# SBUF placement: large tiles moved to a common 512-byte phase, small index tiles moved behind the big ones, unused LayerNorm scratch and one index tile dropped

A Trainium2 kernel in raw Bass, reviewed for correctness before it was run.

## The reference

~~~python
import numpy as np
import jax
import jax.numpy as jnp
def _softmax(x, axis=-1):
    return jax.nn.softmax(x, axis=axis)
def _gelu(x):
    return jax.nn.gelu(x, approximate=True)
def _silu(x):
    return jax.nn.silu(x)
def _sigmoid(x):
    return jax.nn.sigmoid(x)
def _layernorm(x, axis=-1, eps=1e-05):
    m = jnp.mean(x, axis=axis, keepdims=True)
    v = jnp.var(x, axis=axis, keepdims=True)
    return (x - m) / jnp.sqrt(v + eps)
def _scatter_add(tgt, idx, src, axis=0):
    return tgt.at[idx].add(src)
def _segment_sum(src, seg, n):
    return jax.ops.segment_sum(src, seg, n)
kernel_name = 'mk_decoder_postln_d1_seqx_r4_6032bb'
def setup_inputs(seed: int=0):
    np.random.seed(seed)
    _w = jnp.asarray
    def _rec_inputs():
        import jax
        import jax.numpy as jnp
        _rk = jax.random.key(seed)
        x = -0.000125 + 0.9999 * jax.random.normal(jax.random.fold_in(_rk, 1), (4, 512, 512), jnp.float32)
        _lenS = 512 - jax.random.randint(jax.random.fold_in(_rk, 7), (4,), 0, max(1, 512 // 4) + 1, jnp.int32)
        _lenS2 = 512 - jax.random.randint(jax.random.fold_in(_rk, 8), (4,), 0, max(1, 512 // 4) + 1, jnp.int32)
        itok_BxS_13_99985 = jax.random.randint(jax.random.fold_in(_rk, 11), (4, 512), 13, 99986, jnp.int32)
        _ctx_2048P = jax.random.normal(jax.random.fold_in(_rk, 12), (4, 16, 512), jnp.float32)
        _ctx_2048c = jax.random.dirichlet(jax.random.fold_in(_rk, 512), 0.3 * jnp.ones((16,), jnp.float32), (4, 512))
        _ctx_2048t = jnp.einsum('bsk,bkd->bsd', _ctx_2048c, _ctx_2048P)
        _ctx_2048t = _ctx_2048t * jax.lax.rsqrt(jnp.mean(jnp.square(_ctx_2048t)) + 1e-12) * 0.953939
        ctx_2048 = 6.82029e-06 + 0.0200006 * (_ctx_2048t + 0.3 * jax.random.normal(jax.random.fold_in(_rk, 612), (4, 512, 512), jnp.float32))
        return (x, itok_BxS_13_99985, ctx_2048)
    x, itok_BxS_13_99985, ctx_2048 = _rec_inputs()
    def _L0_attn_setup():
        import jax, jax.numpy as jnp
        import numpy as np
        HEADS = 16
        key = jax.random.key(seed)
        ks = jax.random.split(key, 5)
        B, T, D = (2, 512, 512)
        s = 0.02
        return {'x': jax.random.normal(ks[0], (B, T, D), dtype=jnp.float32), 'Wq': jax.random.normal(ks[1], (D, D), dtype=jnp.float32) * s, 'Wk': jax.random.normal(ks[2], (D, D), dtype=jnp.float32) * s, 'Wv': jax.random.normal(ks[3], (D, D), dtype=jnp.float32) * s, 'Wo': jax.random.normal(ks[4], (D, D), dtype=jnp.float32) * s}
    _L0_attn_all = _L0_attn_setup()
    _L0_attn_in = {k: v for k, v in _L0_attn_all.items() if k in ('Wq', 'Wk', 'Wv', 'Wo')}
    del _L0_attn_all
    def _L0_xattn_setup():
        import jax, jax.numpy as jnp
        import numpy as np
        B, S, D = (4, 1024, 512)
        E = 4
        F = 2048 // E
        VOCAB = 25000
        key = jax.random.key(seed)
        k1, k2, k3, k4, k5 = jax.random.split(key, 5)
        hidden_states = jax.random.normal(k1, (B, S, D), dtype=jnp.float32)
        token_ids = jax.random.randint(k2, (B, S), 0, VOCAB, dtype=jnp.int64)
        Wg = jax.random.normal(k3, (E, F, D), dtype=jnp.float32) * 0.02
        Wu = jax.random.normal(k4, (E, F, D), dtype=jnp.float32) * 0.02
        Wd = jax.random.normal(k5, (E, D, F), dtype=jnp.float32) * 0.02
        return {'hidden_states': hidden_states, 'token_ids': token_ids, 'Wg': Wg, 'Wu': Wu, 'Wd': Wd}
    _L0_xattn_all = _L0_xattn_setup()
    _L0_xattn_in = {k: v for k, v in _L0_xattn_all.items() if k in ()}
    del _L0_xattn_all
    def _L0_ffn_setup():
        import jax, jax.numpy as jnp
        import numpy as np
        def _sparsify_2to4(h):
            B, S, I = h.shape
            g = h.reshape(B, S, I // 4, 4)
            a = jnp.abs(g)
            _, idx = jax.lax.top_k(a, 2)
            pos = jnp.arange(4)
            mask = (pos == idx[..., 0:1]) | (pos == idx[..., 1:2])
            return (g * mask.astype(g.dtype)).reshape(B, S, I)
        key = jax.random.key(seed)
        k1, k2, k3, k4 = jax.random.split(key, 4)
        B, S, H, I = (4, 512, 512, 2048)
        x = jax.random.normal(k1, (B, S, H), dtype=jnp.float32)
        w_gate = jax.random.normal(k2, (H, I), dtype=jnp.float32) / np.sqrt(H)
        w_up = jax.random.normal(k3, (H, I), dtype=jnp.float32) / np.sqrt(H)
        w_down = jax.random.normal(k4, (I, H), dtype=jnp.float32) / np.sqrt(I)
        return {'x': x, 'w_gate': w_gate, 'w_up': w_up, 'w_down': w_down}
    _L0_ffn_all = _L0_ffn_setup()
    _L0_ffn_in = {k: v for k, v in _L0_ffn_all.items() if k in ('w_gate', 'w_up', 'w_down')}
    del _L0_ffn_all
    return {'x': x, 'itok_BxS_13_99985': itok_BxS_13_99985, 'ctx_2048': ctx_2048, 'L0_attn_Wq': _L0_attn_in['Wq'], 'L0_attn_Wk': _L0_attn_in['Wk'], 'L0_attn_Wv': _L0_attn_in['Wv'], 'L0_attn_Wo': _L0_attn_in['Wo'], 'L0_ffn_w_gate': _L0_ffn_in['w_gate'], 'L0_ffn_w_up': _L0_ffn_in['w_up'], 'L0_ffn_w_down': _L0_ffn_in['w_down']}
def reference(x, itok_BxS_13_99985, ctx_2048, L0_attn_Wq, L0_attn_Wk, L0_attn_Wv, L0_attn_Wo, L0_ffn_w_gate, L0_ffn_w_up, L0_ffn_w_down):
    import jax
    import jax.numpy as jnp
    def _L0_attn_ref(x, Wq, Wk, Wv, Wo):
        import jax, jax.numpy as jnp
        import numpy as np
        HEADS = 16
        B, T, _ = x.shape
        H = HEADS
        Dh = Wq.shape[1] // H
        q = (x @ Wq).reshape(B, T, H, Dh)
        k = (x @ Wk).reshape(B, T, H, Dh)
        v = (x @ Wv).reshape(B, T, H, Dh)
        scores = jnp.einsum('bthd,bshd->bhts', q, k)
        mask = jnp.tril(jnp.ones((T, T), dtype=scores.dtype))
        scores = scores * mask
        attn = jax.nn.softmax(scores / T ** 0.5, axis=-1)
        out = jnp.einsum('bhts,bshd->bthd', attn, v).reshape(B, T, H * Dh)
        return out @ Wo
    def _L0_xattn_ref(hidden_states, token_ids, Wg, Wu, Wd):
        import jax, jax.numpy as jnp
        import numpy as np
        B, S, D = (4, 1024, 512)
        E = 4
        F = 2048 // E
        VOCAB = 25000
        tokens_per_expert = VOCAB // E
        tid = jnp.clip(token_ids, 0, VOCAB - 1)
        expert_ids = jnp.minimum(tid // tokens_per_expert, E - 1)
        out = jnp.zeros_like(hidden_states)
        for e in range(E):
            g = jax.nn.silu(jnp.einsum('bsd,fd->bsf', hidden_states, Wg[e]))
            u = jnp.einsum('bsd,fd->bsf', hidden_states, Wu[e])
            y = jnp.einsum('bsf,df->bsd', g * u, Wd[e])
            out = jnp.where((expert_ids == e)[..., None], y, out)
        return out
    def _L0_ffn_ref(x, w_gate, w_up, w_down):
        import jax, jax.numpy as jnp
        import numpy as np
        def _sparsify_2to4(h):
            B, S, I = h.shape
            g = h.reshape(B, S, I // 4, 4)
            a = jnp.abs(g)
            _, idx = jax.lax.top_k(a, 2)
            pos = jnp.arange(4)
            mask = (pos == idx[..., 0:1]) | (pos == idx[..., 1:2])
            return (g * mask.astype(g.dtype)).reshape(B, S, I)
        h = jax.nn.silu(jnp.einsum('bsh,hi->bsi', x, w_gate)) * jnp.einsum('bsh,hi->bsi', x, w_up)
        h_sparse = _sparsify_2to4(h)
        return jnp.einsum('bsi,ih->bsh', h_sparse, w_down)
    x = _layernorm(x + _L0_attn_ref(x, L0_attn_Wq, L0_attn_Wk, L0_attn_Wv, L0_attn_Wo), axis=-1)
    x = _layernorm(x + _L0_xattn_ref(x, itok_BxS_13_99985, ctx_2048, ctx_2048, ctx_2048), axis=-1)
    x = _layernorm(x + _L0_ffn_ref(x, L0_ffn_w_gate, L0_ffn_w_up, L0_ffn_w_down), axis=-1)
    return x
_drawn_inputs = setup_inputs
def setup_inputs(seed=0):
    import zlib
    import numpy as np
    out = dict(_drawn_inputs(seed))
    spreads = {}
    factors = {'L0_attn_Wq': 8.0, 'L0_attn_Wk': 8.0, 'L0_attn_Wv': 3.335, 'L0_attn_Wo': 3.335}
    for name, (base, spread) in spreads.items():
        noise = np.random.default_rng([zlib.crc32(name.encode()), seed]).standard_normal(out[name].shape)
        drawn = base * np.exp(spread * noise) if base else spread * noise
        out[name] = jnp.asarray(drawn.astype(out[name].dtype))
    for name, factor in factors.items():
        out[name] = (out[name] * factor).astype(out[name].dtype)
    return out
~~~

## The kernel before

This version passed the check below.

Parts that the change does not touch are left out, as marked.

~~~python
from contextlib import ExitStack
import concourse.bass as bass
from concourse import mybir
F32 = mybir.dt.float32
F32R = mybir.dt.float32r
BF16 = mybir.dt.bfloat16
F16 = mybir.dt.float16
I32 = mybir.dt.int32
ALU = mybir.AluOpType
ACT = mybir.ActivationFunctionType
AX = mybir.AxisListType
P = 128
HEADS = 16
EPS = 1e-5
NEG = -3.0e38
def wait_apart(eng, passed, waits):
    for sem, value in waits:
        eng.wait_ge(sem, value)
    eng.sem_inc(passed, 1)
def matmul3(pe, out, a, b, steps, first=0, last=None):
    chain = [(k, i, j) for k in range(steps) for i, j in ((0, 0), (0, 1), (1, 0))]
    last = len(chain) if last is None else last
    for n in range(first, last):
        k, i, j = chain[n]
        ins = pe.matmul(out, a(k, i), b(k, j), start=(n == 0), stop=(n == len(chain) - 1))
    return ins
def attention(nc, w_dram, w_split, stacks, ident, idx_all, x_t, x_raw, s_xraw, x_rows,
              sorted_rows, s_sc, route, context, scratch, B, T, D):
    KT = D // P
    NB = T // P
    HD = D // HEADS
    SLOTS = P // HD
    HPT = P // HD
    NM = D // P
    UPH = NB - 1
    UPM = HPT * UPH
    UPB = NM * UPM
    AHEAD_S, AHEAD_MAX, AHEAD_HI, AHEAD_LO, AHEAD_V = 3, 2, -1, -1, -2
    RP = 4
    scale = 1.0 / float(T) ** 0.5
    wh, wl = w_split
    with ExitStack() as ctx:
        def sb(name, shape, dt):
            return ctx.enter_context(nc.sbuf_tensor(name, shape, dt))
        def sem(name):
            return ctx.enter_context(nc.semaphore(name))
        x_turned = x_raw[:, :].rearrange("p (k t) -> p k t", k=KT)
        x_res = x_raw[:, :].rearrange("p (r d) -> p r d", r=NB)
        x_hl = [sb("x_hi", [P, KT, T], F32R), sb("x_lo", [P, KT, T], F32R)]
        qk_hl = [[sb(f"{n}_{h}", [P, T], F32R) for h in ("hi", "lo")] for n in "qk"]
        stack_all = stacks[:, 0:4 * HPT * T].rearrange("p (s i h t) -> p s i h t", s=2, i=2, h=HPT)
        stack = [[stack_all[:, side, i] for i in range(2)] for side in range(2)]
        V0, V1, V2, ONE, VW = HD, 2 * HD, 0, 3 * HD, 3 * HD + 2
        v3 = sb("v3", [P, NB, HEADS, VW], BF16)
        v_rest = [sb(f"v_rest{i}", [P, D], F32) for i in range(2)]
        v_tail = sb("v_tail", [P, NB - 1, D], F32)
        probs = [sb(f"probs{i}", [P, T], F32) for i in range(RP)]
        pt_hi = [sb(f"pt_hi{i}", [P, T], F16) for i in range(RP)]
        pt_lo = [sb(f"pt_lo{i}", [P, T], F16) for i in range(RP)]
        o_raw = sb("o_raw", [P, NB, HEADS, HD], F32)
        o_part = [sb(f"o_part{i}", [P, NB, VW], F32) for i in range(2)]
        o_tmp = [sb(f"o_tmp{i}", [P, NB - 1, HPT, HD], F32) for i in range(2)]
        ot_hl = [[sb(f"ot_{h}{i}", [P, KT, P], F32R) for i in range(2)] for h in ("hi", "lo")]
        mask = sb("mask", [P, T], F32)
        minus_one = sb("minus_one", [P, 1], F32)
        eps = sb("ln1_eps", [P, 1], F32)
        ones_bf = sb("ones_bf", [P, P], BF16)
        smax = sb("smax", [P, NB, HEADS], F32)
        nmax = sb("nmax", [P, NB, HEADS], F32)
        rsum = sb("rsum", [P, NB, HEADS], F32)
        c_up = sb("c_up", [P, NB, HEADS], F32)
        n_up = sb("n_up", [P, NB, HEADS], F32)
        den = sb("den", [P, NB, HEADS], F32)
        den2 = sb("den2", [P, NB, HEADS], F32)
        rinv = sb("rinv", [P, NB, HEADS], F32)
        z = [sb(f"z{i}", [P, D], F32) for i in range(NB)]
        s_pad = sem("s_pad")
        def quarters(t):
            return t.rearrange("p (k n) -> p k n", k=KT)
        head, rest = slice(0, P), slice(P, D)
        v_raw = [probs[k][:, :] for k in range(KT)]
        wo_raw = [z[k][:, :] for k in range(KT)]
        qk_raw = [quarters(z[0][:, :]), quarters(z[1][:, :]),
                  quarters(o_raw[:, 0:NB - 1, :, :].rearrange("p r h d -> p (r h d)")),
                  quarters(v_tail[:, :, :].rearrange("p r d -> p (r d)"))]
        s_x0 = [sem(f"s_x0{k}") for k in range(KT)]
# ... lines 87 to 94 left out
        issued = sb("issued", [P, 1], F32)
        ln = LayerNorm(nc, ctx, "ln1", D)
        bank = [ctx.enter_context(nc.psum_tensor(f"bank{i}", [P, 512], F32)) for i in range(8)]
        S, TP, OB, PJ = bank[0:3], bank[3:5], bank[5:7], bank[7]
        VB, OT, WB = bank[0:4], bank[5:7], (bank[4], bank[7])
        SF = [(bank[3], bank[5], bank[6])] + [(bank[3],) * 3] * (B - 1)
        SR, TR, OR = len(S), len(TP), len(OB)
# ... lines 102 to 154 left out
        G_AHEAD = 4
# ... lines 156 to 158 left out
        LAST_ROW_AT = 2
        SPLIT_FROM, SPLIT_TO = 21, 30
        LAST = B - 1
        LB = (PJ, S[0], S[1], S[2])
        turn_at = {25: 0, 33: 1, 46: 2}
        MOST, ALL = 3 * (KT - 1), 3 * KT
# ... lines 165 to 171 left out
        ALONE = HEADS - 1
        def sum_parts(eng, side, b, c):
            part = [o_part[c % 2][:, :, i:i + HD] for i in (V0, V1, V2)]
            n = 3 * (b if side else b * ALONE + c)
            eng.wait_ge(s_oe, b * HEADS + c + 1)
            eng.tensor_tensor(part[1], part[1], part[2], ALU.add).then_inc(s_os[side], 1)
            eng.tensor_copy(rsum[:, :, c:c + 1], o_part[c % 2][:, :, ONE:ONE + 1]).then_inc(s_os[side], 1)
            eng.wait_ge(s_os[side], PRIMED + n + 1)
            eng.tensor_tensor(o_raw[:, :, c, :], part[0], part[1], ALU.add).then_inc(s_os[side], 1)
        def norm_heads(eng, side, b, m):
            per_batch = (NM - 1, 1)[side]
# ... lines 183 to 211 left out
        PRIMED = 1
# ... lines 213 to 217 left out
        NCONST = 6 + NB
        @block.gpsimd
        def _(pool):
# ... lines 221 to 224 left out
            def v_last(b, j):
                pool.wait_ge(s_v1, b * NB + j + 1)
                pool.tensor_tensor(v3[:, j, :, V2:V2 + HD], v_rest[j % 2][:, :].rearrange("p (h d) -> p h d", d=HD),
                                   v3[:, j, :, V1:V1 + HD], ALU.subtract).then_inc(s_v2, 1)
            pool.sem_inc(s_os[0], PRIMED)
            pool.sem_inc(s_os[1], PRIMED)
# ... lines 231 to 295 left out
        def _(sp):
# ... lines 297 to 304 left out
            def stack_in(b, g):
# ... lines 306 to 309 left out
                for slot, half in enumerate(order):
                    sp.dma_start(stack[side][m % 2][slot * HD:(slot + 1) * HD, :, :].bitcast(F32),
                                 scratch[side][half].rearrange("(h r) t -> r h t", r=HD)).then_inc(s_st[side], 16)
            def stack_up(b, g):
                halves_out(b, g)
# ... lines 315 to 358 left out
        def _(pe):
# ... lines 360 to 394 left out
            def values(b, u):
                m, h, rows = units[u]
                c = m * HPT + h
                if u % UPH == 0 and c >= OR:
                    pe.wait_ge(s_oe, b * HEADS + c - OR + 1)
                pe.wait_ge(s_lo, b * UPB + u + 1)
                for r, place in places_of(rows)[0]:
# ... lines 402 to 407 left out
                ins.then_inc(s_pv, 1)
            def v_product(j, fresh=False, steps=range(KT)):
                for k0 in steps:
                    if fresh:
# ... lines 412 to 525 left out
        def _(act):
# ... lines 527 to 532 left out
            def exps(b, u):
# ... lines 534 to 536 left out
                if u >= RP:
                    act.wait_ge(s_T, b * UPB + u - RP + 1)
                for r, at in places_of(rows)[0]:
                    ins = act.activation(probs[u % RP][:, at:at + cols(r)], S[u % SR][:, at:at + cols(r)], ACT.Exp,
                                         bias=nmax[:, r, c:c + 1])
                ins.then_inc(s_e, 1)
            def hi(b, u):
                n = places_of(units[u][2])[1]
                act.wait_ge(s_T, b * UPB + u + 1)
                if u >= RP:
                    act.wait_ge(s_pv, b * UPB + u - RP + 1)
                act.activation(pt_hi[u % RP][:, 0:n], TP[u % TR][:, 0:n], ACT.Copy).then_inc(s_hi, 1)
            def x_split(b, k):
                if b == 0:
# ... lines 551 to 554 left out
            def v_split(b, blocks):
                for j in blocks:
                    act.wait_ge(s_vp, b * NB + j + 1)
                    act.activation(v3[:, j, :, V0:V0 + HD], VB[j][:, :].rearrange("p (h d) -> p h d", d=HD), ACT.Copy).then_inc(s_v0, 1)
                for j in blocks:
                    act.wait_ge(s_vr, b * NB + j + 1)
# ... lines 561 to 659 left out
        def _(dve):
# ... lines 661 to 676 left out
            def negated(b, u):
                m, h, rows = units[u]
                c = m * HPT + h
                rs = slice(rows[-1], rows[0] + 1, 2) if len(rows) > 1 else slice(rows[0], rows[0] + 1)
                dve.wait_ge(s_mx, (b * HEADS + c) * NB + rows_done[u % UPH])
                if u in x_lo_met and b < LAST:
                    for r in rows:
# ... lines 684 to 688 left out
                else:
                    dve.tensor_scalar(nmax[:, rs, c:c + 1], smax[:, rs, c:c + 1], -1.0, None,
                                      ALU.mult).then_inc(s_nm, 1)
            def lo(b, u):
                n = places_of(units[u][2])[1]
                dve.wait_ge(s_hi, b * UPB + u + 1)
# ... lines 695 to 700 left out
            def v_split(b, blocks):
                for j in blocks:
                    dve.wait_ge(s_v0, b * NB + j + 1)
                    dve.wait_ge(s_v2, b * NB + max(j - 1, 0))
                    dve.tensor_tensor(v_rest[j % 2][:, :].rearrange("p (h d) -> p h d", d=HD),
                                      VB[j][:, :].rearrange("p (h d) -> p h d", d=HD), v3[:, j, :, V0:V0 + HD],
                                      ALU.subtract).then_inc(s_vr, 1)
            def v_above(b, n):
# ... lines 709 to 715 left out
            def turned_lo(b, r):
                dve.wait_ge(s_oth, b * NB + r + 1)
                if r >= 2:
                    dve.wait_ge(s_wo, b * NB + r - 1)
                dve.tensor_tensor(ot_hl[1][r % 2][:, :, :].rearrange("p k t -> p (k t)"), OT[r % 2][:, :],
                                  ot_hl[0][r % 2][:, :, :].rearrange("p k t -> p (k t)").bitcast(F32),
                                  ALU.subtract).then_inc(s_otl, 1)
            def group_lo(m):
# ... lines 724 to 736 left out
            def batch(b, more):
                places = (routing, route.places(dve))[b] if b < 2 else iter(())
                for u in range(0 if b > 0 else -AHEAD_MAX, UPB - AHEAD_LO):
# ... lines 740 to 744 left out
                    if u + AHEAD_LO >= 0:
                        lo(b, u + AHEAD_LO)
                    if fresh:
                        negated(b, u + AHEAD_MAX)
# ... lines 749 to 759 left out
                if not more:
# ... lines 761 to 763 left out
                    for r in range(NB):
                        add_x(b, r)
                        if r > 0:
                            ln.turn_round(dve, ln.shift[:, r - 1, :], b * NB + r - 1, r - 1, ln.s_sh)
                        statistics(b, r)
                    ln.turn_round(dve, None, B * NB - 1, NB - 1, None)
# ... lines 770 to 796 left out
                x_split(0, k)
            qk_lo(1)
            for k in range(KT):
                dve.wait_ge(s_wh, 2 + k + 1)
                dve.tensor_tensor(wl[2][:, k, :], v_raw[k], wh[2][:, k, :].bitcast(F32),
                                  ALU.subtract).then_inc(s_wl, 1)
            split_proj(0, 0)
            qk_lo(2)
            split_proj(0, 1)
            qk_lo(3)
            routing = route.chain(dve, counts[0], counts[1])
            for j in range(NB):
                v_split(0, (j,))
                if j == 0:
                    next(routing)
            next(routing)
            split_proj(0, 2)
            dve.wait_ge(s_const, NCONST)
            for b in range(B):
                batch(b, b < B - 1)
class LayerNorm:
    def __init__(self, nc, ctx, name, D, ring=4):
        self.D = D
        sb = lambda n, shape: ctx.enter_context(nc.sbuf_tensor(f"{name}_{n}", shape, F32))
        self.stats = sb("stats", [P, ring, 6])
        self.mv = sb("mv", [P, ring, 2])
        self.var = sb("var", [P, ring, 1])
        self.r = sb("r", [P, ring, 1])
        self.half = sb("half", [P, 1])
        self.s_half = ctx.enter_context(nc.semaphore(f"{name}_s_half"))
        self.s_passed = [ctx.enter_context(nc.semaphore(f"{name}_s_passed{i}")) for i in range(2)]
        self.s_st = ctx.enter_context(nc.semaphore(f"{name}_s_stats"))
        self.s_mv = ctx.enter_context(nc.semaphore(f"{name}_s_mv"))
        self.s_ve = ctx.enter_context(nc.semaphore(f"{name}_s_ve"))
        self.s_r = ctx.enter_context(nc.semaphore(f"{name}_s_r"))
        self.minus = sb("minus", [P, ring, 1])
        self.shift = sb("moved", [P, ring, 1])
        self.s_nm = ctx.enter_context(nc.semaphore(f"{name}_s_minus"))
        self.s_sh = ctx.enter_context(nc.semaphore(f"{name}_s_sh"))
    def start(self, pool):
        pool.memset(self.half[:, :], -0.5).then_inc(self.s_half, 1)
    def statistics(self, dve, z, s_z, z_count, n, i):
        dve.wait_ge(s_z, z_count)
        dve.bn_stats(self.stats[:, i, :], z[:, :]).then_inc(self.s_st, 1)
        wait_apart(dve, self.s_passed[0], [(self.s_st, n + 1)])
        dve.bn_aggr(self.mv[:, i, :], self.stats[:, i, :]).then_inc(self.s_mv, 1)
    def scale(self, dve, z, out, n, i, s_out):
        dve.wait_ge(self.s_r, n + 1)
        dve.tensor_scalar(out[:, :], z[:, :], self.mv[:, i, 0:1], self.r[:, i, :], ALU.subtract,
                          ALU.mult).then_inc(s_out, 1)
    def root(self, act, eps, n, i):
        act.wait_ge(self.s_mv, n + 1)
        act.activation(self.var[:, i, :], self.mv[:, i, 1:2], ACT.Sqrt, bias=eps).then_inc(self.s_ve, 1)
    def turn_round(self, dve, shift, n, i, s_shift):
        dve.wait_ge(self.s_ve, n + 1)
        dve.reciprocal(self.r[:, i, :], self.var[:, i, :]).then_inc(self.s_r, 1)
        if shift is None:
            return
        dve.wait_ge(self.s_r, n + 1)
        dve.scalar_tensor_tensor(out=shift, in0=self.mv[:, i, 0:1], scalar=-1.0, in1=self.r[:, i, :],
                                 op0=ALU.mult, op1=ALU.mult).then_inc(s_shift, 1)
    def scale_act(self, act, z, out, shift, n, i, s_shift, shift_count, s_out):
        act.wait_ge(s_shift, shift_count)
        act.activation(out, z, ACT.Identity, scale=self.r[:, i, :], bias=shift).then_inc(s_out, 1)
    def rstd(self, pool, n, i, shifted=True):
        wait_apart(pool, self.s_passed[1], [(self.s_mv, n + 1)])
        pool.tensor_scalar(self.var[:, i, :], self.mv[:, i, 1:2], EPS, None, ALU.add).then_inc(self.s_ve, 1)
        if shifted:
            pool.tensor_scalar(self.minus[:, i, :], self.mv[:, i, 0:1], -1.0, None, ALU.mult).then_inc(self.s_nm, 1)
        pool.wait_ge(self.s_ve, n + 1)
        pool.tensor_tensor(self.r[:, i, :], self.var[:, i, :], self.half[:, :], ALU.pow).then_inc(self.s_r, 1)
        if shifted:
            pool.wait_ge(self.s_nm, n + 1)
            pool.wait_ge(self.s_r, n + 1)
            pool.tensor_tensor(self.shift[:, i, :], self.minus[:, i, :], self.r[:, i, :],
                               ALU.mult).then_inc(self.s_sh, 1)
class Route:
    def __init__(self, nc, ctx, tok_src, idx_all, tile_expert, slot_idx, place_idx, N, E, VOCAB):
        NT = N // P
        NS = NT + E - 1
        self.NT, self.NS, self.E, self.per_expert = NT, NS, E, VOCAB // E
        self.N, self.tok_src, self.idx_all, self.tile_expert = N, tok_src, idx_all, tile_expert
        self.slot_idx, self.place_idx = slot_idx, place_idx
        def sb(name, shape, dt=F32):
            return ctx.enter_context(nc.sbuf_tensor(name, shape, dt))
        self.tok = sb("tok_sb", [P, NT], I32)
        self.tok_f = sb("tok_f", [P, NT])
        self.ge = sb("ge", [P, E + 1, NT])
# ... lines 885 to 889 left out
        self.rank = sb("rank", [P, E, NT])
        self.n_pad = sb("n_pad", [P, E], I32)
        self.n_tiles = sb("n_tiles", [P, E], I32)
        self.n_rows = sb("n_rows", [P, E], I32)
        self.rows_f = sb("rows_f", [P, E])
        self.base = sb("base", [P, E])
        self.at = sb("at", [P, E, NT])
        self.at2 = sb("at2", [P, E, NT])
        self.pos = sb("pos", [P, NT])
        self.tile_i = sb("tile_i", [P, NS], I32)
        self.tile_f = sb("tile_f", [P, NS])
        self.past = sb("past", [P, E - 1, NS])
        self.expert_f = sb("expert_f", [P, NS])
        self.slot_i = sb("slot_i", [P, NS], I32)
        self.slot_f = sb("slot_f", [P, NS])
        self.shift = sb("shift", [P, NS])
        self.end = sb("end", [P, NS])
        self.valid = sb("valid", [P, NS])
# ... lines 908 to 912 left out
        self.s_place = ctx.enter_context(nc.semaphore("s_place"))
        self.s_tok, self.s_c, self.s_v, self.s_m = [ctx.enter_context(nc.semaphore(n))
# ... lines 915 to 919 left out
        self.PAD_DONE = 2 + E + 2 * (E - 1) + 2
        self.pad_idx = sb("pad_idx", [P, self.PADS], I32)
        self.pad_at = sb("pad_at", [P, self.PADS])
        self.pad_over = sb("pad_over", [P, E - 1, self.PADS])
        self.s_idx_all = ctx.enter_context(nc.semaphore("s_idx_all"))
# ... lines 925 to 933 left out
    def count(self, pe, ones, inside, tiles):
        pe.wait_ge(self.s_c, 4)
        pe.wait_ge(self.s_v, self.N_ONEHOT)
        flat = self.onehot_bf[:, :, :].rearrange("p e t -> p (e t)")
        pe.matmul(inside, self.before[:, :], flat, start=True, stop=True)
        pe.matmul(tiles, ones, flat, start=True, stop=True).then_inc(self.s_m, 1)
    def chain(self, dve, inside, tiles):
        E, NT = self.E, self.NT
# ... lines 942 to 1012 left out
        yield
        did(ready().tensor_copy(self.tile_expert[:, :], self.expert_f[:, :]))
        yield
        ready().tensor_copy(self.idx_all[:, :], self.pos[:, :]).then_inc(self.s_idx_all, 1)
    def places(self, dve):
        E, NT, NS, per, base, past = self.E, self.NT, self.NS, self.per, self.base, self.past
        first, gap, stop, shift, end, at, at2 = (self.first, self.gap, self.stop, self.shift, self.end, self.at,
                                                 self.at2)
        count = [0]
# ... lines 1022 to 1055 left out
        yield
        for acc, by, start in ((shift, self.gap_step, gap), (end, self.stop_step, stop)):
            did(ready().tensor_scalar(acc[:, :], past[:, 0, :], by[:, 1:2], start[:, 0:1], ALU.mult, ALU.add))
            yield
# ... lines 1060 to 1064 left out
        yield
        did(ready().scalar_tensor_tensor(out=end[:, :], in0=shift[:, :], scalar=float(self.N), in1=self.valid[:, :],
                                         op0=ALU.add, op1=ALU.mult))
        yield
        did(ready().scalar_tensor_tensor(out=shift[:, :], in0=self.slot_f[:, :], scalar=float(self.N), in1=end[:, :],
                                         op0=ALU.add, op1=ALU.subtract))
        yield
        did(ready().tensor_copy(self.slot_idx[:, :], shift[:, :]))
        yield
        did(ready().tensor_tensor(at[:, :, :], at2[:, :, :], gap[:, :].unsqueeze(2).broadcast_to([P, E, NT]),
# ... lines 1075 to 1078 left out
        did(ready().tensor_reduce(self.pos[:, :], at2[:, :, :].rearrange("p e t -> p t e"), AX.X, ALU.add))
        yield
        did(ready().tensor_copy(self.place_idx[:, :], self.pos[:, :]))
class ContextHalves:
    def __init__(self, nc, ctx, src, raw, hi, lo):
        self.src, self.raw, self.hi, self.lo = src, raw, hi, lo
        self.s_in = [ctx.enter_context(nc.semaphore(f"s_ctx{e}")) for e in range(len(raw))]
        self.s_hi = ctx.enter_context(nc.semaphore("s_mh"))
        self.s_lo = ctx.enter_context(nc.semaphore("s_ml"))
    def load(self, sp, e):
        sp.dma_start(self.raw[e], self.src[e]).then_inc(self.s_in[e], 16)
    def cut_hi(self, act, e):
        act.wait_ge(self.s_in[e], 16)
        act.activation(self.hi[:, e], self.raw[e], ACT.Copy).then_inc(self.s_hi, 1)
    def cut_lo(self, dve, e):
        dve.wait_ge(self.s_hi, e + 1)
        dve.tensor_tensor(self.lo[:, e], self.raw[e], self.hi[:, e].bitcast(F32), ALU.subtract).then_inc(self.s_lo, 1)
class FfnWeights:
    RING = 4
    def __init__(self, nc, ctx, D, J):
        KT = D // P
        self.raw = [ctx.enter_context(nc.sbuf_tensor(f"fw_raw{i}", [P, D], F32)) for i in range(self.RING)]
        self.gate_up = [[ctx.enter_context(nc.sbuf_tensor(f"{n}_{h}", [P, J, KT, P], F32R)) for h in ("hi", "lo")]
                        for n in ("wg", "wu")]
        self.s_raw = [ctx.enter_context(nc.semaphore(f"s_fraw{i}")) for i in range(self.RING)]
        self.s_hi = ctx.enter_context(nc.semaphore("s_ph"))
        self.s_lo = ctx.enter_context(nc.semaphore("s_pl"))
    def place(self, i, half):
        return self.gate_up[i % 2][half][:, i // 2, :, :].rearrange("p k n -> p (k n)")
    def load(self, sp, n, i, src):
        if not isinstance(n, int) or n >= self.RING:
            sp.wait_ge(self.s_lo, n - self.RING + 1)
        sp.dma_start(self.raw[i % self.RING][:, :], src).then_inc(self.s_raw[i % self.RING], 16)
    def cut_hi(self, act, n, i, dst):
        act.wait_ge(self.s_raw[i % self.RING], (n - i % self.RING) * (16 // self.RING) + 16)
        act.activation(dst, self.raw[i % self.RING][:, :], ACT.Copy).then_inc(self.s_hi, 1)
    def cut_lo(self, dve, n, i, dst, hi):
        dve.wait_ge(self.s_hi, n + 1)
        dve.tensor_tensor(dst, self.raw[i % self.RING][:, :], hi.bitcast(F32), ALU.subtract).then_inc(self.s_lo, 1)
def late(nc, big, x2, context, ident, tile_expert, slot_idx, place_idx, sorted_rows, s_sc, ordered_rows, order_dram, weights,
         gate, up, down, out_rows, N, E, D, I):
    KT = D // P
    NS = N // P + E - 1
    RING = weights.RING
    RR = 4
    J = 4
    TW = 512
    RW = TW // P
    CH = J * P
    NCH = I // CH
    NR = N // TW
    NT = N // P
    GUP, DP = 2 * J, J
    PIECES = GUP + DP
    LINKS = 11
    EARLY = NS - 8
    TURN = NS - RW
    m_hl = [context.hi, context.lo]
    src = sorted_rows.rearrange("(t p) d -> t p d", p=P)
    blocks = ordered_rows[0:N, :].rearrange("(r i p) d -> r p i d", p=P, i=RW)
    xt = [b[:, 0:KT * N].rearrange("p (k n) -> p k n", k=KT) for b in big]
    with ExitStack() as ctx:
        def sb(name, shape, dt=F32, at=ctx):
            return at.enter_context(nc.sbuf_tensor(name, shape, dt))
        def sem(name):
            return ctx.enter_context(nc.semaphore(name))
        ln2 = LayerNorm(nc, ctx, "ln2", D)
        ln3 = LayerNorm(nc, ctx, "ln3", D, 8)
        token = sb("token", [P, NT], I32)
        order = sb("order", [P, NT], I32)
        eps = sb("eps", [P, 1])
        root_of_eps = sb("root_of_eps", [P, 1])
        sums, minus_mean, squares, spread = [sb(f"ln3_{x}", [P, RW, 1]) for x in ("sums", "minus_mean", "squares", "spread")]
        shift = sb("ln3_shift", [P, 2 * RW])
        hs = [sb(f"hs_{x}", [P, J, TW], F32R) for x in ("hi", "lo")]
        fsg = [sb(f"fsg{i}", [P, TW]) for i in range(2)]
        h0 = sb("h0", [P, J, TW])
        with ExitStack() as ectx:
            ext = [[sb(f"xt_{h}{i}", [P, KT, P], F32R, ectx) for i in range(2)] for h in ("hi", "lo")]
            gt = [[sb(f"gt_{h}{i}", [P, KT, P], F32R, ectx) for i in range(2)] for h in ("hi", "lo")]
            rows = [sb(f"rows{i}", [P, D], F32, ectx) for i in range(RR)]
            z = [sb(f"ez{i}", [P, D], F32, ectx) for i in range(2)]
            y = [sb(f"y{i}", [P, D], F32, ectx) for i in range(2)]
            sg = [sb(f"sg{i}", [P, D], F32, ectx) for i in range(2)]
            gu = [sb(f"gu{i}", [P, D], F32, ectx) for i in range(2)]
        wd = [sb(f"wd_{h}", [P, J, D], F32R) for h in ("hi", "lo")]
        mag = sb("mag", [P, J, TW])
        h = [h0, sb("h1", [P, J, TW])]
        wins = sb("wins", [P, J, TW], BF16)
        beats = sb("beats", [P, 6, TW], BF16)
        wg, wu = weights.gate_up
        bank = [ctx.enter_context(nc.psum_tensor(f"f_bank{i}", [P, 512], F32)) for i in range(8)]
        XB, EU, EG, EY = bank[0:2], bank[2:4], bank[4:6], bank[6:8]
        GB, UB, YB = bank[0:2], bank[2:4], bank[4:8]
        s_ml = context.s_lo
        s_rows = [sem(f"s_rows{i}") for i in range(RR)]
        s_eT, s_eh, s_el = sem("s_eT"), sem("s_eTh"), sem("s_eTl")
        s_eu, s_esg, s_gu = sem("s_eu"), sem("s_esg"), sem("s_gu")
        s_gT, s_gh, s_gl = sem("s_gT"), sem("s_gTh"), sem("s_gTl")
        s_ey, s_ez, s_ye = sem("s_ey"), sem("s_ez"), sem("s_ye")
# ... lines 1179 to 1203 left out
        def chunks(eng, body):
            body(0, True, False)
            with eng.Fori(1, NCH - 1) as c:
                body(c, False, False)
            body(NCH - 1, False, True)
        def landed(n):
            return [(s_yd[0], (n // 2 + 1) * 16), (s_yd[1], (n + 1) // 2 * 16)]
# ... lines 1211 to 1263 left out
        def _(pool):
            def place(n):
                wait_apart(pool, s_passed, [(s_ye, n + 1)])
                pool.indirect_dma_start(ordered_rows, bass.IndirectOffsetOnAxis(slot_idx[:, n:n + 1], 0),
                                        y[n % 2][:, :], None).then_inc(s_yd[n % 2], 16)
            def write(t):
                wait_apart(pool, s_passed, [(s_x3, t + 1)])
                pool.indirect_dma_start(out_rows, bass.IndirectOffsetOnAxis(order[:, t:t + 1], 0),
                                        x2[:, t, :], None).then_inc(s_out, 16)
            pool.wait_ge(s_sc, NT * 16)
            ln2.start(pool)
            ln3.start(pool)
            pool.memset(eps[:, :], EPS).then_inc(s_eps, 1)
            pool.iota(token[:, :], [[P, NT]], base=0, channel_multiplier=1).then_inc(s_tok, 1)
            for n in range(NS):
                ln2.rstd(pool, n, n % 4, False)
                place(n)
            wait_apart(pool, s_passed, [(s_tok, 1), (s_acc, 2 * RW)])
            for t in range(NT):
                pool.indirect_dma_start(order_dram, bass.IndirectOffsetOnAxis(place_idx[:, t:t + 1], 0),
                                        token[:, t:t + 1], None).then_inc(s_order, 16)
            wait_apart(pool, s_passed, [(s_order, NT * 16)])
            pool.dma_start(order[:, :], order_dram.rearrange("(t p) a -> p (t a)", p=P),
                           allow_slow_non_contiguous=True).then_inc(s_order_in, 16)
            wait_apart(pool, s_passed, [(s_order_in, 16)])
            for r in range(NR - 2):
# ... lines 1290 to 1293 left out
            def rstd_of_squares(n):
# ... lines 1295 to 1297 left out
                pool.wait_ge(s_rs, 3 * n + 1)
                pool.tensor_tensor(ln3.r[:, i, :], spread[:, n, :], ln3.half[:, :], ALU.pow).then_inc(s_rs, 1)
                pool.wait_ge(s_rs, 3 * n + 2)
                pool.tensor_tensor(shift[:, n:n + 1], minus_mean[:, n, :], ln3.r[:, i, :], ALU.mult).then_inc(s_rs, 1)
            for pair in range(RW // 2):
                for n in (2 * pair, 2 * pair + 1):
# ... lines 1304 to 1538 left out
        def _(dve):
            def lo(dst_hl, banks, i, s_in, s_out, n):
                dve.wait_ge(s_in, n + 1)
                dve.tensor_tensor(dst_hl[1][i][:, :, :].rearrange("p k t -> p (k t)"), banks[i][:, :],
# ... lines 1543 to 1630 left out
            def rounded(t):
                n = t - (NT - 2 * RW)
                ln3.turn_round(dve, shift[:, n:n + 1], t - RW, t % 8, s_shift)
            def add_with_sum(c, r, ts):
                n = c * NR + r
# ... lines 1636 to 1651 left out
            def statistics(c, r, t):
                ln3.statistics(dve, x2[:, r * RW + t, :], s_acc, RW * (c * NR + r) + t + 1, r * RW + t, (r * RW + t) % 8)
            def norm_rows(r):
                for t in range(RW):
                    rows = x2[:, r * RW + t, :]
                    ln3.scale(dve, rows, rows, r * RW + t, (r * RW + t) % 8, s_x3)
            def body(c, first, last):
                for v in range(NR * J):
# ... lines 1660 to 1686 left out
            context.cut_lo(dve, 2)
            lo(ext, XB, 0, s_eh, s_el, 0)
            context.cut_lo(dve, 3)
            lo(ext, XB, 1, s_eh, s_el, 1)
            tiles(dve, step)
            for p in range(RING, 2 * RING):
# ... lines 1693 to 1704 left out
            for t in range(RW):
                at = NT - RW + t
                add_up(*last, False, (t,))
                ln3.statistics(dve, x2[:, at, :], s_acc, RW * ((NCH - 1) * NR + NR - 1) + t + 1, at - RW, at % 8)
                if t > 0:
                    rounded(at - 1)
            rounded(NT - 1)
def build(nc, x, x_t, tok, ctx_t, wq, wk, wv, wo, gate, up, down, out):
    B, T, D = x.shape
    N = B * T
    E = ctx_t.shape[0]
    I = down.shape[0]
    VOCAB = 25000
    KT = D // P
    NB = T // P
    NS = N // P + E - 1
    def scratch(name, shape):
        return nc.dram_tensor(name, shape, F32, kind="Internal").ap()
    qk_dram = [[scratch(f"{n}_{h}_dram", [P, T]) for h in ("hi", "lo")] for n in "qk"]
    sorted_rows = scratch("sorted_dram", [NS * P, D])
    ordered_rows = scratch("ordered_dram", [N + NS * P, D])
    order_dram = nc.dram_tensor("order_dram", [N, 1], I32, kind="Internal").ap()
    with ExitStack() as ctx:
        def sb(name, shape, dt):
            return ctx.enter_context(nc.sbuf_tensor(name, shape, dt))
        def sem(name):
            return ctx.enter_context(nc.semaphore(name))
        ident = sb("ident", [P, P], F32)
        idx_all = sb("idx_all", [P, N // P], I32)
        tile_expert = sb("tile_expert", [P, NS], I32)
        slot_idx = sb("slot_idx", [P, NS], I32)
        place_idx = sb("place_idx", [P, N // P], I32)
        s_xraw = sem("s_xraw")
        s_sc = sem("s_sc")
        big = [sb(f"big_{h}", [P, max(E * KT * D, KT * N)], F32R) for h in ("hi", "lo")]
        with nc.sbuf_tensor("w_qk", [P, 4, KT, D], F32R) as w_qk_tile:
            w_qk = w_qk_tile[:, :, :, :]
        rows_kept = sb("rows_kept", [P, N // P, D], F32)
        hi_lo = [b[:, 0:E * KT * D].rearrange("p (e k n) -> p e k n", e=E, k=KT) for b in (big[1], big[0])]
        context = ContextHalves(nc, ctx, ctx_t.rearrange("e (k p) n -> e p k n", p=P),
                                [rows_kept[:, e * KT:(e + 1) * KT, :] for e in range(E)], *hi_lo)
        x2 = rows_kept[:, :, :]
        with ExitStack() as actx:
            x_raw = actx.enter_context(nc.sbuf_tensor("x_raw", [P, KT * T], F32))
            w_vo = big[0][:, 0:4 * KT * D].rearrange("p (i k n) -> p i k n", i=4, k=KT)
            w_split = [[w_qk[:, i], w_qk[:, 2 + i], w_vo[:, i], w_vo[:, 2 + i]] for i in range(2)]
            x_t = x_t.rearrange("b (k p) t -> b p k t", p=P)
            w_dram = [w.rearrange("(k p) n -> p k n", p=P) for w in (wq, wk, wv, wo)]
            attention(nc, w_dram, w_split, big[1], ident, idx_all, x_t, x_raw, s_xraw,
                      x.rearrange("b (r p) d -> b p r d", p=P), sorted_rows, s_sc,
                      Route(nc, actx, tok, idx_all, tile_expert, slot_idx, place_idx, N, E, VOCAB), context, qk_dram, B, T, D)
        weights = FfnWeights(nc, ctx, D, 4)
        late(nc, big, x2, context, ident, tile_expert, slot_idx, place_idx, sorted_rows, s_sc, ordered_rows, order_dram,
             weights, gate, up, down.rearrange("(c p j) n -> c p j n", p=P, j=4), out.rearrange("b t d -> (b t) d"),
             N, E, D, I)
def kernel(x, itok_BxS_13_99985, ctx_2048, L0_attn_Wq, L0_attn_Wk, L0_attn_Wv, L0_attn_Wo, L0_ffn_w_gate,
           L0_ffn_w_up, L0_ffn_w_down):
    import numpy as np
    from concourse import bacc
    from concourse.bass_utils import run_bass_kernel_spmd
# ... lines 1765 to 1781 left out
    }
    nc = bacc.Bacc("TRN2", target_bir_lowering=False, num_devices=1)
    aps = [nc.dram_tensor(n, a.shape, mybir.dt.from_np(a.dtype), kind="ExternalInput").ap()
           for n, a in arrays.items()]
    out = nc.dram_tensor("out", x.shape, F32, kind="ExternalOutput").ap()
# ... lines 1787 to 1790 left out
~~~

## The change

The change is meant to make the large SBUF tensors start at the same offset, 128 bytes modulo 512. It sets out to do so with a small padding helper, `go_home`, and by moving odd-sized tiles behind the large ones. In attention, `probs`, `o_raw` and `ot_hl` now follow `x_hl`, so they share its phase. The late phase pays for the padding by leaving out the `minus` and `moved` tiles where no shift is computed, and by loading the row order into the `token` tile. The arithmetic and the synchronisation are meant to stay as they were.

~~~diff
--- before.py
+++ after.py
@@ -16,8 +16,13 @@
 def wait_apart(eng, passed, waits):
     for sem, value in waits:
         eng.wait_ge(sem, value)
     eng.sem_inc(passed, 1)
+HOME = 128
+def go_home(nc, ctx, name):
+    short = (HOME - nc.sbuf_base) % 512
+    if short:
+        ctx.enter_context(nc.sbuf_tensor(name, [P, short // 4], F32))
 def matmul3(pe, out, a, b, steps, first=0, last=None):
     chain = [(k, i, j) for k in range(steps) for i, j in ((0, 0), (0, 1), (1, 0))]
     last = len(chain) if last is None else last
     for n in range(first, last):
@@ -45,23 +50,24 @@
         def sem(name):
             return ctx.enter_context(nc.semaphore(name))
         x_turned = x_raw[:, :].rearrange("p (k t) -> p k t", k=KT)
         x_res = x_raw[:, :].rearrange("p (r d) -> p r d", r=NB)
+        go_home(nc, ctx, "in_front_of_x")
         x_hl = [sb("x_hi", [P, KT, T], F32R), sb("x_lo", [P, KT, T], F32R)]
+        probs = [sb(f"probs{i}", [P, T], F32) for i in range(RP)]
+        o_raw = sb("o_raw", [P, NB, HEADS, HD], F32)
+        ot_hl = [[sb(f"ot_{h}{i}", [P, KT, P], F32R) for i in range(2)] for h in ("hi", "lo")]
         qk_hl = [[sb(f"{n}_{h}", [P, T], F32R) for h in ("hi", "lo")] for n in "qk"]
         stack_all = stacks[:, 0:4 * HPT * T].rearrange("p (s i h t) -> p s i h t", s=2, i=2, h=HPT)
         stack = [[stack_all[:, side, i] for i in range(2)] for side in range(2)]
         V0, V1, V2, ONE, VW = HD, 2 * HD, 0, 3 * HD, 3 * HD + 2
         v3 = sb("v3", [P, NB, HEADS, VW], BF16)
         v_rest = [sb(f"v_rest{i}", [P, D], F32) for i in range(2)]
         v_tail = sb("v_tail", [P, NB - 1, D], F32)
-        probs = [sb(f"probs{i}", [P, T], F32) for i in range(RP)]
         pt_hi = [sb(f"pt_hi{i}", [P, T], F16) for i in range(RP)]
         pt_lo = [sb(f"pt_lo{i}", [P, T], F16) for i in range(RP)]
-        o_raw = sb("o_raw", [P, NB, HEADS, HD], F32)
         o_part = [sb(f"o_part{i}", [P, NB, VW], F32) for i in range(2)]
         o_tmp = [sb(f"o_tmp{i}", [P, NB - 1, HPT, HD], F32) for i in range(2)]
-        ot_hl = [[sb(f"ot_{h}{i}", [P, KT, P], F32R) for i in range(2)] for h in ("hi", "lo")]
         mask = sb("mask", [P, T], F32)
         minus_one = sb("minus_one", [P, 1], F32)
         eps = sb("ln1_eps", [P, 1], F32)
         ones_bf = sb("ones_bf", [P, P], BF16)
@@ -814,9 +820,9 @@
             dve.wait_ge(s_const, NCONST)
             for b in range(B):
                 batch(b, b < B - 1)
 class LayerNorm:
-    def __init__(self, nc, ctx, name, D, ring=4):
+    def __init__(self, nc, ctx, name, D, ring=4, shifted=True):
         self.D = D
         sb = lambda n, shape: ctx.enter_context(nc.sbuf_tensor(f"{name}_{n}", shape, F32))
         self.stats = sb("stats", [P, ring, 6])
         self.mv = sb("mv", [P, ring, 2])
@@ -828,10 +834,11 @@
         self.s_st = ctx.enter_context(nc.semaphore(f"{name}_s_stats"))
         self.s_mv = ctx.enter_context(nc.semaphore(f"{name}_s_mv"))
         self.s_ve = ctx.enter_context(nc.semaphore(f"{name}_s_ve"))
         self.s_r = ctx.enter_context(nc.semaphore(f"{name}_s_r"))
-        self.minus = sb("minus", [P, ring, 1])
-        self.shift = sb("moved", [P, ring, 1])
+        if shifted:
+            self.minus = sb("minus", [P, ring, 1])
+            self.shift = sb("moved", [P, ring, 1])
         self.s_nm = ctx.enter_context(nc.semaphore(f"{name}_s_minus"))
         self.s_sh = ctx.enter_context(nc.semaphore(f"{name}_s_sh"))
     def start(self, pool):
         pool.memset(self.half[:, :], -0.5).then_inc(self.s_half, 1)
@@ -1096,8 +1103,9 @@
 class FfnWeights:
     RING = 4
     def __init__(self, nc, ctx, D, J):
         KT = D // P
+        go_home(nc, ctx, "in_front_of_weights")
         self.raw = [ctx.enter_context(nc.sbuf_tensor(f"fw_raw{i}", [P, D], F32)) for i in range(self.RING)]
         self.gate_up = [[ctx.enter_context(nc.sbuf_tensor(f"{n}_{h}", [P, J, KT, P], F32R)) for h in ("hi", "lo")]
                         for n in ("wg", "wu")]
         self.s_raw = [ctx.enter_context(nc.semaphore(f"s_fraw{i}")) for i in range(self.RING)]
@@ -1141,20 +1149,21 @@
         def sb(name, shape, dt=F32, at=ctx):
             return at.enter_context(nc.sbuf_tensor(name, shape, dt))
         def sem(name):
             return ctx.enter_context(nc.semaphore(name))
-        ln2 = LayerNorm(nc, ctx, "ln2", D)
-        ln3 = LayerNorm(nc, ctx, "ln3", D, 8)
+        ln2 = LayerNorm(nc, ctx, "ln2", D, shifted=False)
+        ln3 = LayerNorm(nc, ctx, "ln3", D, 8, shifted=False)
         token = sb("token", [P, NT], I32)
-        order = sb("order", [P, NT], I32)
+        order = token
         eps = sb("eps", [P, 1])
         root_of_eps = sb("root_of_eps", [P, 1])
         sums, minus_mean, squares, spread = [sb(f"ln3_{x}", [P, RW, 1]) for x in ("sums", "minus_mean", "squares", "spread")]
         shift = sb("ln3_shift", [P, 2 * RW])
         hs = [sb(f"hs_{x}", [P, J, TW], F32R) for x in ("hi", "lo")]
         fsg = [sb(f"fsg{i}", [P, TW]) for i in range(2)]
         h0 = sb("h0", [P, J, TW])
         with ExitStack() as ectx:
+            go_home(nc, ectx, "in_front_of_ext")
             ext = [[sb(f"xt_{h}{i}", [P, KT, P], F32R, ectx) for i in range(2)] for h in ("hi", "lo")]
             gt = [[sb(f"gt_{h}{i}", [P, KT, P], F32R, ectx) for i in range(2)] for h in ("hi", "lo")]
             rows = [sb(f"rows{i}", [P, D], F32, ectx) for i in range(RR)]
             z = [sb(f"ez{i}", [P, D], F32, ectx) for i in range(2)]
@@ -1728,19 +1737,20 @@
         def sb(name, shape, dt):
             return ctx.enter_context(nc.sbuf_tensor(name, shape, dt))
         def sem(name):
             return ctx.enter_context(nc.semaphore(name))
+        go_home(nc, ctx, "in_front_of_ident")
         ident = sb("ident", [P, P], F32)
-        idx_all = sb("idx_all", [P, N // P], I32)
-        tile_expert = sb("tile_expert", [P, NS], I32)
-        slot_idx = sb("slot_idx", [P, NS], I32)
-        place_idx = sb("place_idx", [P, N // P], I32)
         s_xraw = sem("s_xraw")
         s_sc = sem("s_sc")
         big = [sb(f"big_{h}", [P, max(E * KT * D, KT * N)], F32R) for h in ("hi", "lo")]
         with nc.sbuf_tensor("w_qk", [P, 4, KT, D], F32R) as w_qk_tile:
             w_qk = w_qk_tile[:, :, :, :]
         rows_kept = sb("rows_kept", [P, N // P, D], F32)
+        idx_all = sb("idx_all", [P, N // P], I32)
+        tile_expert = sb("tile_expert", [P, NS], I32)
+        slot_idx = sb("slot_idx", [P, NS], I32)
+        place_idx = sb("place_idx", [P, N // P], I32)
         hi_lo = [b[:, 0:E * KT * D].rearrange("p (e k n) -> p e k n", e=E, k=KT) for b in (big[1], big[0])]
         context = ContextHalves(nc, ctx, ctx_t.rearrange("e (k p) n -> e p k n", p=P),
                                 [rows_kept[:, e * KT:(e + 1) * KT, :] for e in range(E)], *hi_lo)
         x2 = rows_kept[:, :, :]
~~~

## The check

The check is the build for the chip, then a run in the instruction-level simulator with its race detector on. The run must end, and the outputs must be finite and agree with the reference within bounds. The ways it can end:

A. it passes
B. a data race: two accesses to the same memory (SBUF, PSUM or DRAM) that nothing orders, a PSUM bank conflict among them
C. a semaphore race: a wait that different increments can meet, or an increment or clear that is not ordered with a wait and can change what the wait sees
D. deadlock or hang: instructions wait on each other for ever, whether the build finds the cycle, the simulator stops, or the run times out
E. NaN or inf turns up in an output or on the way
F. wrong values: finite, but they differ from the reference by more than the check allows
G. a read of memory that was never written or still holds another tile's data, or an access out of bounds
H. the build refuses the kernel: no space, an operand or instruction that the hardware rules do not allow, or a check of the builder such as low-precision accumulation
I. the chip stops the program with an error

## The review, before the run

No instruction, wait or increment changes. What can break is space, a missing tile, or a new overlap between tensors that share addresses at different times.

**w_qk under rows_kept.** `w_qk` is released at once and `rows_kept` takes its place. Both are 32768 B per partition (4·4·512·4 and 16·512·4). `idx_all`, `tile_expert`, `slot_idx` and `place_idx` now start exactly behind both, so weights cannot run over the indices. Safe.

**order = token.** Pool writes `token` by iota and waits `(s_tok, 1)`. The 16 indirect DMAs read it, and `wait_apart(pool, s_passed, [(s_order, NT * 16)])` stands before the DMA that overwrites it. `(s_order_in, 16)` then precedes the `write` calls. Shape and dtype match. Safe.

**shifted=False.** The visible ln2 call is `ln2.rstd(pool, n, n % 4, False)`. For ln3, `turn_round` gets the separate `shift` tile, `rstd_of_squares` uses `minus_mean` and `shift`, and `norm_rows` uses `scale`, which needs no shift. ln1 keeps the default, which its `ln.shift[:, r - 1, :]` needs. An ln3 `rstd` with the default flag in the hidden `NR - 2` loop would fail the build. That is unlikely, since `scale` consumes no shift.

**Space.** The skill's SBUF page puts usable space near 208 KiB, or 212992 B. The late phase peaks with `wd`, `mag`, `h1`, `wins` and `beats`.
- Before the change it sums to about 212.5 to 212.8 thousand bytes, depending on rounding.
- With 32-byte rounding, the four index tiles take 320 B, and the padding up to the weights costs 192 B in all. The dropped tiles return 64+64+64 = 192 B, a net of zero.
- Packed, the pad is 232 B against 160 B saved, a net of +72 B.
- `in_front_of_ext` is off the peak, because `ectx` needs about 2 KiB less than what replaces it.
- Attention gains at most one pad per `go_home`, and its visible tiles leave over 1 KiB.

This is tight but consistent.

**Attention to late.** `fw_raw` used to sit exactly on `x_raw`. It now ends about 200 B further on, over the first Route tiles (`tok`, `tok_f`, part of `ge`), which appear to serve only the early routing. The last scatter DMAs may still be reading attention's `z`. That address range falls mostly under `sg` and `gu`, as before. Those are written only after rows come back from `sorted_rows`, hence after `s_sc`.

**Expert tiles to FFN, the place least to be trusted.** `ext` and `wd` used to start at one address.
- `wd_lo` meets the tail of `ext_lo1`. DVE gets there after the last tile's down product.
- `mag` meets the tail of `gt_lo1`. It is computed from FFN products of which PE issues the last after its last `gt` read.
- `h1` meets the tail of `rows3`, which earlier DVE and PE work has consumed.
- `beats` meets the tail of `sg1`, which DVE reads to form `gu`; before the comparisons it waits with `dve.wait_ge(s_gT, NS)` for PE's transposes of `gu`.
- `wins` meets the tail of `y[1]`, which the scatter of tile 17 reads by DMA. A wait on `s_yd[1]` ≥ 144 orders that.

The old layout already put `h1[:, 2:4]` on `y`, so the FFN code must reach that wait by the second round. Round 0's `wins` come only after all four `h` pieces and the comparisons. Turning round 3 also depends on `landed(18)`. The wait therefore most likely comes first, but the lines are hidden. A miss would be a data race.

**Uninitialised reads and numerics.** The padding is never accessed and every moved tile keeps its writers. Values are unchanged.

A 0.72, B 0.13, C 0.01, D 0.01, E 0.01, F 0.02, G 0.02, H 0.07, I 0.01

Forecast: A

## The result

The version failed with a data race.

~~~text
RaceCondition: Single-core race (core 0)
WRITE(wins) without proper synchronization with prior op READ(y1) that updates s_yd1 to 144, but this WRITE only waited on s_yd1 >= 128. The prior op is SDMA packets on SWDGE queue 0 (qPoolDynamic) engines 0,1,2,3,4,5,6,7,8,9,10,11,12,13,14,15 (#36 on engine 0).
Prior Instruction I-9523 :  PL DMACopy out=[dt.float32@ordered_dram_set:[[512, 4480], [1, 512]]] in=[dt.float32@y1_set:[[512, 128], [1, 512]], dt.int32@slot_idx_set+17:[[19, 128], [1, 1]], R[Pool_last_index_9521]] queue=qPoolDynamic mode=Copy oob_is_err=True cce_op=AluOpType.bypass single_packet=False ant_dge_precooked=False  update:S[s_yd1]+=16
Current Instruction I-14736 : DVE TensorTensor wait:S[s_ch]>=3 out=[dt.bfloat16@wins_set:[[2048, 128], [1536, 2], [1, 512]]] in=[dt.bfloat16@beats_set:[[3072, 128], [1024, 2], [1, 512]], dt.bfloat16@beats_set+512:[[3072, 128], [1536, 2], [1, 512]]] op=AluOpType.add  update:S[s_ch]++1
~~~

## The repair

A later version passed the same check. Against the failing version:

~~~diff
--- before.py
+++ after.py
@@ -13,19 +13,19 @@
 HEADS = 16
 EPS = 1e-5
 NEG = -3.0e38
 def wait_apart(eng, passed, waits):
     for sem, value in waits:
         eng.wait_ge(sem, value)
     eng.sem_inc(passed, 1)
 HOME = 128
 def go_home(nc, ctx, name):
-    short = (HOME - nc.sbuf_base) % 512
+    short = (HOME - (nc.sbuf_base + 31) // 32 * 32) % 512
     if short:
         ctx.enter_context(nc.sbuf_tensor(name, [P, short // 4], F32))
 def matmul3(pe, out, a, b, steps, first=0, last=None):
     chain = [(k, i, j) for k in range(steps) for i, j in ((0, 0), (0, 1), (1, 0))]
     last = len(chain) if last is None else last
     for n in range(first, last):
         k, i, j = chain[n]
         ins = pe.matmul(out, a(k, i), b(k, j), start=(n == 0), stop=(n == len(chain) - 1))
     return ins
@@ -1598,18 +1598,20 @@
                         dve.wait_ge(s, value)
                 dve.tensor_tensor(h[r % 2][:, j, :], UB[v % 2][:, :], fsg[v % 2][:, :], ALU.mult).then_inc(s_h, 1)
             def pair(x, i, j, tw):
                 return x[:, i:j + 1:j - i, tw]
             def compare(c, r, half=None):
                 n, tw = c * NR + r + (half or 0), tokens(half)
                 dve.wait_ge(s_mag, n + 1)
                 if isinstance(n, int) and n == 0:
                     dve.wait_ge(s_gT, NS)
+                    for s, value in landed(NS - 1):
+                        dve.wait_ge(s, value)
                 for i, at in ((0, 0), (1, 3), (2, 5)):
                     w = J - 1 - i
                     dve.tensor_tensor(beats[:, at:at + w, tw],
                                       mag[:, i:i + 1, tw].broadcast_to([P, w, tw.stop - tw.start]),
                                       mag[:, i + 1:J, tw], ALU.is_ge).then_inc(s_ch, 1)
                 dve.wait_ge(s_ch, LINKS * n + 3)
             def choose(c, r, half=None):
                 n, tw = c * NR + r + (half or 0), tokens(half)
                 hr = h[r % 2]
~~~

## Which parts matter

Each of these was run through the same check:

- only the part of the repair at lines 22 to 22 (from `short = (HOME - nc.sbuf_base) % 512`) of the failing version: failed with a data race, as before
- only the part of the repair at lines 1607 to 1607 (from `for i, at in ((0, 0), (1, 3), (2, 5)):`) of the failing version: passed the check

## Why

The fault is `go_home(nc, ectx, "in_front_of_ext")`. It moves the expert tiles, but not the FFN tiles that later take over the same addresses. No wait was added for the new overlap.

Offsets per partition, counted from the end of `h0`, where `ectx` begins and where `wd` starts once `ectx` closes:

| Expert tiles, before the change | Bytes | FFN tiles | Bytes |
|---|---|---|---|
| `ext`, `gt` | 0–16384 | `wd` hi, lo | 0–16384 |
| `rows` | 16384–24576 | `mag` | 16384–24576 |
| `z`, `y` | 24576–32768 | `h1` | 24576–32768 |
| `sg` | 32768–36864 | `wins` | 32768–36864 |
| `gu` | 36864–40960 | `beats` | 36864–43008 |

In the old layout `y` lies wholly under `h1`, and `wins` lies exactly on `sg`. The pad adds S bytes, at most 512, to every expert tile and to no FFN tile. If allocations are rounded up to 32 B, S comes to 160. `y1` then covers 30720+S to 32768+S, so its last S bytes lie under the start of `wins`.

`y1` is read by the scatter in `place(n)` for odd n. Here N is 2048 and E is 4, so `NS` is 19 and the odd tiles are 1, 3, …, 17. That is nine scatters of 16 each, so `s_yd1` ends at 144. The message names `slot_idx_set+17`, "updates s_yd1 to 144": this is tile 17, the last odd tile.

The DVE had waited only for 128, which is eight odd scatters, up to tile 15. That fits a wait made before `y1` was refilled for tile 17, but the line is left out.

The write is `wins` with `S[s_ch]>=3`. The repair's context shows `dve.wait_ge(s_ch, LINKS * n + 3)`, so 3 means n = 0, the first round. That round writes `h[0]`, which is `h0` and lies outside the `ectx` range. In the old layout it therefore had no reason to wait for `y`. Before the comparisons of that round the DVE waits for `s_mag` and `dve.wait_ge(s_gT, NS)`. Neither says that tile 17's DMA has finished reading.

The cure is the pair of lines in `compare`: `for s, value in landed(NS - 1):` and `dve.wait_ge(s, value)`. `landed(18)` gives `s_yd0` ≥ 160 and `s_yd1` ≥ 144. The second can be met only when all nine odd scatters are complete. The wait stands ahead of the `beats` writes, and so ahead of `wins` in the DVE's program order. This part alone passed the check. It adds the missing order and does not merely silence the detector. Waiting only for `s_yd1` ≥ 144 should be enough for this pair (not run).

The other part, rounding `nc.sbuf_base` up to 32 in `go_home`, does not remove the race: alone it failed as before. It appears to correct the start phase that the helper aims for. It still leaves a non-zero shift of the expert tiles against the FFN tiles.

Dropping the pad in front of `ext` should also remove the overlap (not run). The evidence does not settle the exact S or which left-out line set the wait for 128. The message reports a single race, and the passing run with the wait alone shows that none remains once the wait is there.

## On a chip

It could do harm: VectorE may overwrite the end of `y1` while the scatter still reads it, and the last columns of tile 17's rows would then reach `ordered_rows` wrong, with no error. This rests on the code, and on the Trainium skill's "DMA: Bandwidth & Descriptors", which takes the full semaphore count as the sign that all of a DMA's data has landed. Whether the scatter is ever late enough in practice is not shown.

## The review in hindsight

The review found the exact pair: "`wins` meets the tail of `y[1]`, which the scatter of tile 17 reads by DMA. A wait on `s_yd[1]` ≥ 144 orders that." It named data race as the result of a miss, then chose A.

The step that went wrong is the conclusion. The review wrote "the FFN code must reach that wait by the second round", which fits the old layout, and then "The wait therefore most likely comes first, but the lines are hidden." A wait needed by the second round was taken to precede a write made in the first.

Printed code spoke against this. `h = [h0, sb("h1", ...)]` has only its second buffer in the `ectx` range, so a round 0 that fills `h0`, as the repair's context confirms, owes `y` nothing. `wins` is one tile, with no second buffer, so its first write falls in round 0. In the old layout `wins` lay exactly on `sg`, so a correct old kernel needed no wait for the scatter before it. For the memory that `h1` shares with `y`, the wait was needed one round later.

The remark that turning round 3 depends on `landed(18)` concerns a later round too and, as the message shows, did not protect round 0. The conclusion open to a reader was that nothing printed from the old design called for this wait before round 0's `wins`, which should have put B well ahead of 0.13.

## What to carry to other kernels

When padding or reordering moves one set of tiles but not the set that reuses its memory, recompute both address maps and list every pair that newly overlaps. For each pair, find a wait that comes before the first write of the new owner. A wait placed for a neighbouring tile may come a round too late. If the old owner's last reader is a DMA, check that the wait can be met only once that DMA has given its full count.
